# A change to a kernel

A Trainium2 kernel in raw Bass. Each change is traced through the code before it is run; then its result is given, and at the end why.

## The inputs

The reference program's inputs, by name, type and shape:

~~~text
x: float32 [1250, 512]
src: int32 [40000]
dst: int32 [40000]
L0_gnn_w_self: float32 [512, 512]
L0_gnn_w_neigh: float32 [512, 512]
L0_gnn_bias: float32 [512]
L0_gnn_gamma: float32 [512]
L0_gnn_beta: float32 [512]
L0_mix_w_qkv: float32 [512, 1536]
L0_mix_proj_mat: float32 [8, 64, 64]
L0_mix_w_proj: float32 [512, 512]
L0_mix_b_proj: float32 [512]
L0_ffn_ln_scale: float32 [512]
L0_ffn_ln_bias: float32 [512]
L0_ffn_shared_in_w: float32 [2048, 512]
L0_ffn_shared_out_w: float32 [512, 1024]
L0_ffn_shared_out_b: float32 [512]
L0_ffn_expert_in_w: float32 [2048, 512]
L0_ffn_expert_out_weight: float32 [8, 512, 1024]
L0_ffn_expert_out_bias: float32 [8, 512]
L0_ffn_group_gate_w: float32 [2, 512]
L0_ffn_expert_gate_w: float32 [8, 512]
L0_ffn_group_bias: float32 [2]
L0_ffn_expert_bias: float32 [8]
~~~

## The kernel

This version passes the check below. Parts that the changes do not touch are left out, as marked.

~~~python
from contextlib import ExitStack
import numpy as np
import concourse.bass as bass
from concourse import mybir
F32 = mybir.dt.float32
F16 = mybir.dt.float16
I32 = mybir.dt.int32
ALU = mybir.AluOpType
ACT = mybir.ActivationFunctionType
AX = mybir.AxisListType
NODES = 1250
EDGES = 40000
DIM = 512
HEADS = 8
HD = DIM // HEADS
HID = 1024
EXP = 8
EPG = 4
P = 125
TILES = NODES // P
C = DIM // 128
J = HID // 128
PAIRS = HEADS // 2
ETILES = EDGES // P
BLK = 125
NBLK = NODES // BLK
SUB = 25
SUBS = BLK // SUB
NSUB = NODES // SUB
CH = 8
KEYS = SUB * TILES
ROUNDS = ETILES // CH
EXTRA = NBLK * (ROUNDS - 1)
ITEMS = EXTRA + 1
FIX = NBLK - 1
KPH = 5
EARLY_K, EARLY_V = 8, 3
KEY_AT = {2: 8, 6: 9}
VAL_AT = {0: 3, 4: 4, 10: 5, 16: 6, 22: 7, 28: 8, 34: 9}
FOLD_AT = {12: 4, 15: 5, 18: 6, 21: 7}
NFIX = FIX * SUBS
EW = ETILES + CH * (ROUNDS + 1)
RING = 4
KRING = 4
ROUND = 1.5 * 2.0 ** 23
EPS = 1e-5
WS = 256.0
HS = 16.0
NSLOT = 8
NSTG = 2
GROUPS = [(0, 4), (4, 4), (8, 2)]
MEANS = [(0, 1, 2), (3, 4, 5), (6, 7), (8, 9)] + [()] * 8
PARTS = [(0, 112), (112, P)]
U_V, U_PROJ, U_SELF, U_NEIGH = 0, 1, 2, 3
U_EIN, U_SIN, U_EXP = 4, 8, 12
U_SOUT = U_EXP + 2 * EXP
UNITS = U_SOUT + 2
TOPK = 2
ST = 128
NT = (TOPK * NODES - EXP) // ST + EXP
NG = NT + 1
ROWW = 2 * HID
def unit_needs(u):
    if u < NSLOT - 2:
        return None
    old = u - NSLOT
    for last, what in ((-1, ("q_mm", 3 * PAIRS)), (U_V, ("kv_mm", TILES)), (U_PROJ, ("pr_mm", TILES)), (U_NEIGH, ("gn_mm", TILES)), (U_EIN + 3, ("eh_mm", 2 * TILES)),
                       (U_SIN + 3, ("h_mm", 3 * J))):
        if old <= last:
            return what
    return "expert", (old - U_EXP) // 2
def build(nc, a, out):
    with ExitStack() as ctx:
        def sb(name, shape, dt=F32):
            return ctx.enter_context(nc.sbuf_tensor(name, shape, dt))
        def sem(name):
            return ctx.enter_context(nc.semaphore(name))
        PS = ctx.enter_context(nc.psum_tensor("banks", [128, 8, 512], F32))
        ps = [PS[:, i, :] for i in range(8)]
# ... lines 80 to 82 left out
        xT = sb("xT", [128, 2, C, NODES], F16)
        nacc, nagg = 2 * NBLK * DIM, 2 * C * NODES
        big = sb("big", [128, nacc + nagg], F16)
        W = sb("W", [128, NSLOT, 2, 2048], F16)
        stg = sb("stg", [128, NSTG, 2048])
        aggacc = big[:, 0:nacc].bitcast(F32).rearrange("p (b d) -> p b d", b=NBLK)
        qphi = big[:, 0:2 * PAIRS * NODES].bitcast(F32).rearrange("p (r n) -> p r n", r=PAIRS)
        scr = big[:, nacc:nacc + nagg].bitcast(F32)
        aggT = big[:, nacc:nacc + nagg].rearrange("p (s c n) -> p s c n", s=2, c=C)
        hT = big[:, 0:2 * J * NODES].rearrange("p (s j n) -> p s j n", s=2, j=J)
        wqk = stg[:, :, :].rearrange("p u n -> p (u n)").rearrange("p (k n) -> p k n", k=8)
        Wqp = W[:, NSLOT - 2:NSLOT, :, :].rearrange("p k s (c n) -> p s k c n", c=C)
        mscr = xnf[:, :, :].rearrange("p t d -> p (t d)")
# ... lines 96 to 104 left out
        def scr_v(t):
            return stv[:, t % 2, :].rearrange("p (r n) -> p r n", r=PAIRS)
        def attn(t):
            return mscr[0:P, 512 * (t % 2):512 * (t % 2) + 512].rearrange("p (z n) -> p z n", z=2)
        def attT(t):
            return mscr[:, 1024 + 1000 * (t % 2):2024 + 1000 * (t % 2)].bitcast(F16)[:, 0:2 * C * P].rearrange(
                "p (s c n) -> p s c n", s=2, c=C)
# ... lines 112 to 116 left out
        kvbd = sb("kvbd", [128, PAIRS, 130])
# ... lines 118 to 132 left out
        L = sb("L", [P, TILES, 10])
# ... lines 134 to 162 left out
        CT = [half16[:, z * NODES:(z + 1) * NODES].rearrange("p (t d) -> p t d", t=TILES) for z in range(2)]
# ... lines 164 to 176 left out
        h_rows = nc.dram_tensor("h_rows", (NODES, ROWW), F16).ap()
        y_rows = nc.dram_tensor("y_rows", ((NT + 2) * ST, DIM), F32).ap()
        tok_of = nc.dram_tensor("tok_of", (NG * ST, 1), I32).ap()
# ... lines 180 to 187 left out
                 "k_mm", "kv_mm", "ring_free", "k_neg", "q_neg", "k_exp", "k_rel", "v_ev", "k_rdy", "kvacc_mm", "kvbd_rdy",
                 "q_mm", "q_exp", "q_rel", "q_rdy",
                 "at_mm", "at_z", "at_rdy", "tT_mm", "tT_h", "tT_rdy", "pr_mm", "pr_add",
                 "gn_mm", "gn_cp",
                 "y_rdy", "yT_mm", "yT_a", "yT_h", "yT_rdy", "gws_rdy", "v_ones", "gate_mm", "gt_req", "gt_exp", "cnt_rdy", "cntT_mm", "cntT_ev",
                 "eh_mm", "eh_silu", "eh_f", "eh_h", "eh_l", "rt_sel", "rt_mm", "tok_zero", "etab_rdy", "slots_rdy", "tok_put", "tok_ld",
                 "g_rdy", "turned", "hg_h", "hg_l", "me_mm", "y_cp", "y_st",
                 "h_mm", "h_silu", "h_f", "h_h", "h_rdy", "so_mm", "so_add", "yg_use", "stored")
        S = {n: sem(n) for n in names}
        hr_st = [sem(f"hr_st{i}") for i in range(2)]
        g_in = [sem(f"g_in{i}") for i in range(2)]
        yg_in = [sem(f"yg_in{i}") for i in range(4)]
        stg_in = [sem(f"stg_in{i}") for i in range(NSTG)]
        block = ctx.enter_context(nc.Block())
        kvb = [ps[3], ps[5]]
        qb = [ps[0], ps[1], ps[2], ps[4]]
        turned = [PS[:, 2 * z:2 * z + 2, :].rearrange("p b (j n) -> p (b j) n", n=ST) for z in range(2)]
        sobank = [ps[i] for i in (5, 6, 7, 0, 1, 2, 3, 4)]
        def late_units(e):
            return range(U_EXP + 2 * e + 6, min(U_EXP + 2 * e + 8, UNITS))
        @block.sync
        def _(sp):
            xv = a["x"].rearrange("(t p) d -> p t d", p=P)
            def rows_in(g):
                t0, nt = GROUPS[g]
                for p0, p1 in PARTS:
                    sp.dma_start(x[p0:p1, t0:t0 + nt, :], xv[p0:p1, t0:t0 + nt, :]).then_inc(S[f"ld_x{g}"], 16)
            rows_in(0)
            sp.dma_start(wqk[:, 0:4, :], a["wqkT"][:, 4:8, :]).then_inc(S["ld_wk"], 16)
            rows_in(1)
            sp.dma_start(scr[0:80, 3940:4440].bitcast(I32), a["dst"].rearrange("(p n) -> p n", p=80)).then_inc(S["ld_edges"], 16)
# ... lines 219 to 247 left out
        def _(pool):
            n_ch = [0]
            def link(ins):
                n_ch[0] += 1
                ins.then_inc(S["pool_ch"], 1)
                pool.wait_ge(S["pool_ch"], n_ch[0])
# ... lines 254 to 262 left out
            g.iota(scr[0:16, 1088:1089].bitcast(I32), pattern=[[1, 1]], base=0, channel_multiplier=1).then_inc(S["iota_rdy"], 1)
            g.iota(scr[0:NBLK, 1300:1300 + EXTRA].bitcast(I32), pattern=[[1, EXTRA]], base=0, channel_multiplier=0).then_inc(S["iota_rdy"], 1)
            link(g.memset(tri[:, :], 0.0))
            link(g.memset(ones[:, :], 1.0))
            link(g.memset(one[:, :], 1.0))
            g.affine_select(out=tri[:, :], in_=tri[:, :], compare_op=ALU.is_ge, fill=1.0, base=0,
                            pattern=[[-1, 128]], channel_multiplier=1).then_inc(S["pool_const"], 1)
            g.memset(kvbd[:, :, :], 0.0).then_inc(S["pool_const"], 1)
            g.memset(ones16[:, :], 1.0).then_inc(S["pool_const"], 1)
            g.iota(kbase[:, :].bitcast(I32), pattern=[[KEYS, NSUB]], base=0, channel_multiplier=0).then_inc(S["iota_rdy"], 1)
# ... lines 273 to 276 left out
            def rows_low(t):
                pool.wait_ge(S["xs_h"], t + 1)
                g.tensor_tensor(xs[:, 1, t, :], xn[:, t, :], xs[:, 0, t, :], ALU.subtract).then_inc(S["xs_l"], 1)
            for t in range(TILES):
                rows_low(t)
            for i in range(FIX):
# ... lines 283 to 289 left out
                pool.wait_ge(S["deg_a"], i + 1)
                g.tensor_tensor(degh[z], degs[z][:, 0:2 * BLK], degs[z][:, 2 * BLK:4 * BLK], ALU.add).then_inc(S["deg_b"], 1)
                pool.wait_ge(S["deg_b"], i + 1)
                g.tensor_tensor(degt[z], degh[z][:, 0:BLK], degh[z][:, BLK:2 * BLK], ALU.add).then_inc(S["deg_c"], 1)
                pool.wait_ge(S["deg_c"], i + 1)
                g.tensor_tensor(degt[z], degt[z], degs[z][:, 4 * BLK:5 * BLK], ALU.add).then_inc(S["deg_rdy"], 1)
            pool.wait_ge(S["ld_bp"], 16)
            pool.wait_ge(S["ring_free"], 1)
# ... lines 298 to 310 left out
            def gather(i):
                g.indirect_dma_start(hg[i % 2], None, h_rows, bass.IndirectOffsetOnAxis(ap=tokidx[:, i:i + 1], axis=0)
                                     ).then_inc(g_in[i % 2], 16)
            def gathered(i):
                pool.wait_ge(g_in[i % 2], 16 * (i // 2 + 1))
                pool.nop().then_inc(S["g_rdy"], 1)
# ... lines 317 to 353 left out
        def _(act):
            s = nc.scalar
            def unit(u):
                act.wait_ge(stg_in[u % NSTG], 16 * (u // NSTG + 1))
                what = unit_needs(u)
                if what and what[0] == "expert":
                    act.wait_ge(S["me_mm"], ends[what[1]] + 1)
                elif what:
                    act.wait_ge(S[what[0]], what[1])
                s.activation(W[:, u % NSLOT, 0, :], stg[:, u % NSTG, :], ACT.Copy, scale=WS).then_inc(S["w_h"], 1)
            sq = [0]
            def sqrts(t0, nt):
                sq[0] += 1
                act.wait_ge(S["sq_req"], sq[0])
                s.activation(rs[:, 1, t0:t0 + nt], rs[:, 0, t0:t0 + nt], ACT.Sqrt).then_inc(S["sq_done"], 1)
            def rows_high(t):
                act.wait_ge(S["xn_rdy"], t + 1)
                s.activation(xs[:, 0, t, :], xn[:, t, :], ACT.Copy).then_inc(S["xs_h"], 1)
            def xT_high(t):
                act.wait_ge(S["xT_mm"], t + 1)
                s.activation(xT[:, 0, :, t * P:(t + 1) * P], ps[t % 2][:, 0:C * P].rearrange("p (c n) -> p c n", c=C),
                             ACT.Copy).then_inc(S["xT_h"], 1)
            def wp_high(n, bank):
                k = (n + 4) % 8
                act.wait_ge(S["wp_mm"], n + 1)
                s.activation(Wqp[:, 0, k // 4, :, (k % 4) * 128:(k % 4) * 128 + 128],
                             bank.rearrange("p (c n) -> p c n", c=C), ACT.Copy, scale=WS).then_inc(S["wp_h"], 1)
            def key_phi(t):
                o = 1024 * (t % 2)
                act.wait_ge(S["k_mm"], t + 1)
                if t >= 2:
                    act.wait_ge(S["k_rdy"], t - 1)
                s.activation(ktmp[:, o:o + 512], ps[6][0:P, :], ACT.Relu, scale=-1 / WS).then_inc(S["k_neg"], 1)
                s.activation(ktmp[:, o + 512:o + 1024], ps[6][0:P, :], ACT.Relu, scale=1 / WS).then_inc(S["k_rel"], 1)
                act.wait_ge(S["k_neg"], t + 1)
                s.activation(ktmp[:, o:o + 512], ktmp[:, o:o + 512], ACT.Exp, scale=-1.0).then_inc(S["k_exp"], 1)
            def value_out(t):
                act.wait_ge(S["kv_mm"], t + 1)
                if t == 0:
                    act.wait_ge(S["xs_l"], 7)
                if t >= 2:
                    act.wait_ge(S["kvacc_mm"], t - 1)
                s.activation(scr_v(t)[:, :, 0:128], ps[7][0:P, :].rearrange("p (r n) -> p r n", r=PAIRS), ACT.Copy,
                             scale=1 / WS).then_inc(S["v_ev"], 1)
            act.wait_ge(S["pool_bd"], 1)
            for h in range(HEADS):
                r, o = h // 2, HD * (h % 2)
                act.dma_start(projbd[o:o + HD, r, o:o + HD], a["proj_mat"][h]).then_inc(S["ld_bd"], 16)
            act.wait_ge(S["pool_const"], 1)
            s.activation(ident16[:, :], ident[:, :], ACT.Copy).then_inc(S["id_rdy"], 1)
            sqrts(*GROUPS[0])
            xT_high(0)
# ... lines 406 to 440 left out
            def counts_out(i, q):
                n = min(2, SUBS - 2 * q)
                s.activation(CT[i % 2][:, :, 2 * SUB * q:2 * SUB * q + SUB * n],
                             ps[q][:, 0:n * KEYS].rearrange("p (d t) -> p t d", t=TILES), ACT.Copy).then_inc(S["ct_rdy"], 1)
            def aggregate_out(i):
                act.wait_ge(S["agg_mm"], i + 1)
                if i == 3:
                    act.wait_ge(S["k_rdy"], TILES)
                s.activation(aggacc[0:BLK, i, :], ps[4][0:BLK, :], ACT.Copy).then_inc(S["agg_ev"], 1)
            for g in range(NFIX):
                i, j = g // SUBS, g % SUBS
                if j in (1, 3, 4):
                    act.wait_ge(S["oh_used"], g + 1)
                    if j == 1 and i >= 2:
                        act.wait_ge(S["agg_mm"], i - 1)
                        act.wait_ge(S["deg_a"], i - 1)
                    counts_out(i, j // 2)
                if j == 4 and i:
                    aggregate_out(i - 1)
                if g in KEY_AT:
                    key_phi(KEY_AT[g])
                if g in VAL_AT:
                    value_out(VAL_AT[g])
                if g in FOLD_AT:
                    wp_high(FOLD_AT[g], ps[6])
            aggregate_out(FIX - 1)
            act.wait_ge(S["tab_rdy"], 1)
            items = act.value_load(tab[0:1, 2 * ITEMS:2 * ITEMS + 1], min_val=1, max_val=ITEMS)
            with act.Fori(0, items) as i:
                for q in range(3):
                    n = min(2, SUBS - 2 * q)
                    act.wait_ge(S["x_used"], i * SUBS + min(2 * q + 2, SUBS))
                    s.activation(CT[0][:, :, 2 * SUB * q:2 * SUB * q + SUB * n],
                                 ps[q][:, 0:n * KEYS].rearrange("p (d t) -> p t d", t=TILES), ACT.Copy).then_inc(S["x_ct"], 1)
            act.wait_ge(S["kvacc_mm"], TILES)
            act.dma_start(bproj[:, :], a["b_proj"].to_broadcast([P, DIM])).then_inc(S["ld_bp"], 16)
            def means_T(b):
                act.wait_ge(S["aT_mm"], b + 1)
                s.activation(aggT[:, 0, :, b * BLK:(b + 1) * BLK], ps[6 + b % 2][:, 0:C * BLK].rearrange("p (c n) -> p c n", c=C),
                             ACT.Copy).then_inc(S["aT_h"], 1)
            n = 0
            for t0, nt in GROUPS:
                for r in range(PAIRS):
                    o, w = 1024 * (n % 2), nt * P
                    act.wait_ge(S["q_mm"], n + 1)
                    if n >= 2:
                        act.wait_ge(S["q_rdy"], n - 1)
                    s.activation(mscr[:, o:o + w], qb[n % 4][:, 0:w], ACT.Relu, scale=-1 / WS).then_inc(S["q_neg"], 1)
                    s.activation(mscr[:, o + 512:o + 512 + w], qb[n % 4][:, 0:w], ACT.Relu, scale=1 / WS).then_inc(S["q_rel"], 1)
                    act.wait_ge(S["q_neg"], n + 1)
                    s.activation(mscr[:, o:o + w], mscr[:, o:o + w], ACT.Exp, scale=-1.0).then_inc(S["q_exp"], 1)
                    for b in (range(3), range(3, NBLK))[n] if n < 2 else ():
                        means_T(b)
                    if n in (4, 8):
                        unit(n // 4)
                    n += 1
            for t in range(TILES):
                act.wait_ge(S["tT_mm"], t + 1)
                if t >= 2:
                    act.wait_ge(S["pr_mm"], t - 1)
                s.activation(attT(t)[:, 0], ps[6 + t % 2][:, 0:C * P].rearrange("p (c n) -> p c n", c=C), ACT.Copy).then_inc(S["tT_h"], 1)
                if 1 <= t <= 6:
                    unit(2 + t)
            def gnn_out(t):
                act.wait_ge(S["gn_mm"], t + 1)
                s.copy(xn[:, t, :], ps[t % 4][0:P, :]).then_inc(S["gn_cp"], 1)
            def yT_high(n):
                (t0, nt), c = GROUPS[n // C], n % C
                o, w = 512 * (n % 2), nt * P
                act.wait_ge(S["yT_mm"], n + 1)
                if n >= 2:
                    act.wait_ge(S["yT_rdy"], n - 1)
                s.activation(ysc[:, o:o + w], ps[6 + n % 2][:, 0:w], ACT.Identity, scale=lnsb[:, 0, c:c + 1],
                             bias=lnsb[:, 1, c:c + 1]).then_inc(S["yT_a"], 1)
                act.wait_ge(S["yT_a"], n + 1)
                s.activation(xT[:, 0, c, t0 * P:t0 * P + w], ysc[:, o:o + w], ACT.Copy).then_inc(S["yT_h"], 1)
            def hid_e(t, us=(0, 1)):
                for u in us:
                    n = 2 * t + u
                    act.wait_ge(S["eh_mm"], n + 1)
                    if n >= 2:
                        act.wait_ge(S["eh_f"], n - 1)
                    s.activation(mscr[0:P, 512 * u:512 * (u + 1)], ps[2 * u][0:P, :], ACT.Silu, scale=1 / WS).then_inc(S["eh_silu"], 1)
                    act.wait_ge(S["eh_f"], n + 1)
                    if t >= 2 and u == 0:
                        act.wait_ge(hr_st[t % 2], 16 * (t // 2))
                    s.activation(hrow[t % 2][:, 512 * u:512 * (u + 1)], mscr[0:P, 1024 + 512 * u:1536 + 512 * u],
                                 ACT.Copy).then_inc(S["eh_h"], 1)
            act.wait_ge(S["tok_zero"], 2)
            act.dma_start(tok_of.rearrange("(p i) o -> p (i o)", p=128), zero_i[:, :]).then_inc(S["y_st"], 16)
# ... lines 531 to 569 left out
            act.wait_ge(S["gt_req"], 1)
            s.activation(gt[:, 1], gt[:, 0], ACT.Exp).then_inc(S["gt_exp"], 1)
            for t in range(5, TILES):
                hid_e(t)
# ... lines 574 to 579 left out
            for t0, nt in GROUPS:
                w = nt * P
                for j in range(J):
# ... lines 583 to 585 left out
                    s.activation(mscr[:, 512 * (n % 2):512 * (n % 2) + w], ps[2 * (n % 2)][:, 0:w], ACT.Silu,
                                 scale=1 / WS).then_inc(S["h_silu"], 1)
                    act.wait_ge(S["h_f"], n + 1)
                    s.activation(hT[:, 0, j, t0 * P:t0 * P + w], mscr[:, 1024 + 512 * (n % 2):1024 + 512 * (n % 2) + w],
                                 ACT.Copy).then_inc(S["h_h"], 1)
                    n += 1
                    if n % 4 == 0 and n <= 16:
# ... lines 593 to 596 left out
            def high(i):
                act.wait_ge(S["turned"], i + 1)
                s.activation(hgT[:, bass.ds(i % 2, 1), 0].rearrange("p z j n -> p (z j) n"), turned[0], ACT.Copy).then_inc(S["hg_h"], 1)
            def result(i):
                act.wait_ge(S["me_mm"], i + 1)
                act.wait_ge(S["y_st"], 16 * i + 16)
                s.activation(yb, ps[4][:, :], ACT.Copy).then_inc(S["y_cp"], 1)
                act.wait_ge(S["y_cp"], i + 1)
                act.dma_start(y_rows[bass.ds(i * ST, ST), :], yb).then_inc(S["y_st"], 16)
# ... lines 606 to 619 left out
        def _(dve):
# ... lines 621 to 623 left out
            def link(ins):
                n_ch[0] += 1
                ins.then_inc(S["dve_ch"], 1)
                dve.wait_ge(S["dve_ch"], n_ch[0])
            def unit(u):
                dve.wait_ge(S["w_h"], u + 1)
                v.scalar_tensor_tensor(out=W[:, u % NSLOT, 1, :], in0=stg[:, u % NSTG, :], scalar=WS,
                                       in1=W[:, u % NSLOT, 0, :], op0=ALU.mult, op1=ALU.subtract).then_inc(S["w_rdy"], 1)
            sq = [0]
            def rsqrt(k, var, eps, t0, nt):
                r = [rs[:, j, t0:t0 + nt] for j in range(8)]
                link(v.tensor_scalar(r[0], var, eps, None, ALU.add))
                sq[0] += 1
                v.tensor_scalar(r[2], r[0], -0.5, None, ALU.mult).then_inc(S["sq_req"], 1)
                dve.wait_ge(S["sq_done"], sq[0])
                link(v.reciprocal(r[3], r[1]))
                link(v.tensor_tensor(r[4], r[3], r[3], ALU.mult))
                link(v.tensor_tensor(r[4], r[4], r[2], ALU.mult))
                link(v.scalar_tensor_tensor(out=r[k], in0=r[4], scalar=1.5, in1=r[3], op0=ALU.add, op1=ALU.mult))
            def stats(src, t0, nt, ready=None):
                for t in range(t0, t0 + nt):
                    if ready is not None:
                        dve.wait_ge(S[ready], t + 1)
                    ins = v.bn_stats(st[:, t, :], src[:, t, :])
                link(ins)
                for t in range(t0, t0 + nt):
                    ins = v.bn_aggr(mv[:, t, :], st[:, t, :])
                link(ins)
            def norm(g):
                t0, nt = GROUPS[g]
                dve.wait_ge(S[f"ld_x{g}"], 16 * len(PARTS))
                stats(x, t0, nt)
                rsqrt(5, mv[:, t0:t0 + nt, 1], EPS, t0, nt)
                for t in range(t0, t0 + nt):
                    v.tensor_scalar(xn[:, t, :], x[:, t, :], mv[:, t, 0:1], rs[:, 5, t:t + 1], ALU.subtract,
                                    ALU.mult).then_inc(S["xn_rdy"], 1)
            def xT_low(t):
                dve.wait_ge(S["xT_h"], t + 1)
                v.tensor_tensor(xT[:, 1, :, t * P:(t + 1) * P], ps[t % 2][:, 0:C * P].rearrange("p (c n) -> p c n", c=C),
                                xT[:, 0, :, t * P:(t + 1) * P], ALU.subtract).then_inc(S["xT_rdy"], 1)
            def wp_low(n, bank):
                k = (n + 4) % 8
                sl = slice((k % 4) * 128, (k % 4) * 128 + 128)
                dve.wait_ge(S["wp_h"], n + 1)
                v.scalar_tensor_tensor(out=Wqp[:, 1, k // 4, :, sl], in0=bank.rearrange("p (c n) -> p c n", c=C), scalar=WS,
                                       in1=Wqp[:, 0, k // 4, :, sl], op0=ALU.mult, op1=ALU.subtract).then_inc(S["wp_rdy"], 1)
            def key_sum(t):
                o = 1024 * (t % 2)
                dve.wait_ge(S["k_exp"], t + 1)
                if t >= KPH:
                    dve.wait_ge(S["kvacc_mm"], t - KPH + 1)
                elif t:
                    dve.wait_ge(S["xs_l"], t)
                v.scalar_tensor_tensor(out=kph[t % KPH], in0=ktmp[:, o:o + 512], scalar=1.0, in1=ktmp[:, o + 512:o + 1024],
                                       op0=ALU.mult, op1=ALU.add).then_inc(S["k_rdy"], 1)
# ... lines 679 to 751 left out
            def start_of(g):
                return dve.value_load(first[0:1, g:g + 1], min_val=0, max_val=ETILES)
            def keys(g, k0):
                v.tensor_tensor(srel[g % KRING], srcP[:, bass.ds(k0, CH)], kbase[:, 0:1].to_broadcast([P, CH]), ALU.add)
                v.tensor_tensor(krel[g % KRING], keyT[:, bass.ds(k0, CH)], kbase[:, g:g + 1].to_broadcast([P, CH]),
                                ALU.subtract).then_inc(S["key_rdy"], 1)
            def onehots(z, k):
                wide = [P, CH // 2, KEYS, 2]
                v.tensor_tensor(oht[z % RING], iotaK.unsqueeze(1).to_broadcast(wide),
                                krel[k].rearrange("p (a b) -> p a b", b=2).unsqueeze(2).to_broadcast(wide), ALU.is_equal)
                wide = [P, CH // 2, 128, 2]
                return v.tensor_tensor(ohp[z % RING], iotaP.unsqueeze(1).to_broadcast(wide),
                                       srel[k].rearrange("p (a b) -> p a b", b=2).unsqueeze(2).to_broadcast(wide), ALU.is_equal)
# ... lines 765 to 778 left out
            def extras_table():
                dve.wait_ge(S["ex_sum"], 2)
                v.memset(tab[0:1, 0:1], 0)
                v.memset(tab[0:1, ITEMS:ITEMS + 1], NBLK - 1)
                v.tensor_copy(tab[0:1, 1:ITEMS], ps[2][0:1, 0:EXTRA])
                v.tensor_copy(tab[0:1, ITEMS + 1:2 * ITEMS], ps[4][0:1, 0:EXTRA])
                link(v.tensor_reduce(scr[0:1, 2640:2641], rounds, AX.X, ALU.add))
                v.tensor_scalar(tab[0:1, 2 * ITEMS:2 * ITEMS + 1], scr[0:1, 2640:2641], 1.0, None, ALU.add).then_inc(S["tab_rdy"], 1)
# ... lines 787 to 792 left out
            for g in range(NFIX):
# ... lines 794 to 803 left out
                if g == 0:
                    dve.wait_ge(S["ex_col"], 1)
                    v.tensor_copy(scr[0:NBLK, 2632:2633], ps[4][0:NBLK, 0:1]).then_inc(S["ex_col"], 1)
                    key_sum(6)
                if g == 1:
# ... lines 809 to 815 left out
                if g - 4 in FOLD_AT:
                    wp_low(FOLD_AT[g - 4], ps[6])
            v.memset(aggacc[0:BLK, FIX, :], 0.0).then_inc(S["x_add"], 1)
            v.memset(cntacc[:, :], 0.0).then_inc(S["x_add"], 1)
            items = dve.value_load(tab[0:1, 2 * ITEMS:2 * ITEMS + 1], min_val=1, max_val=ITEMS)
            with dve.Fori(0, items) as i:
# ... lines 822 to 841 left out
                dve.wait_ge(S["agg_ev"], FIX)
                v.tensor_tensor(aggacc[0:BLK, bass.ds(b, 1), :], ps[4][0:BLK, :].unsqueeze(1), aggacc[0:BLK, bass.ds(b, 1), :], ALU.add).then_inc(S["x_add"], 1)
                v.tensor_tensor(cntacc[:, bass.ds(b, 1)], cntacc[:, bass.ds(b, 1)], kvb[0][0:BLK, 420:421], ALU.add).then_inc(S["x_add"], 1)
                dve.wait_ge(S["x_add"], i * 2 + 2 + 2)
            dve.wait_ge(S["deg_mm"], FIX)
            link(v.tensor_tensor(cntacc[:, 0:FIX], kvb[0][0:BLK, 400:400 + FIX], cntacc[:, 0:FIX], ALU.add))
            v.memset(tab[0:1, 0:1], 0).then_inc(S["ring_free"], 1)
            link(v.tensor_scalar(cntacc[:, :], cntacc[:, :], 1.0, None, ALU.max))
            link(v.reciprocal(cntacc[:, :], cntacc[:, :]))
            for b in range(NBLK):
                v.tensor_scalar(aggacc[0:BLK, b, :], aggacc[0:BLK, b, :], cntacc[:, b:b + 1], None, ALU.mult).then_inc(S["an_rdy"], 1)
            def means_T(b):
                dve.wait_ge(S["aT_h"], b + 1)
                v.tensor_tensor(aggT[:, 1, :, b * BLK:(b + 1) * BLK], ps[6 + b % 2][:, 0:C * BLK].rearrange("p (c n) -> p c n", c=C),
                                aggT[:, 0, :, b * BLK:(b + 1) * BLK], ALU.subtract).then_inc(S["aT_rdy"], 1)
            for b in range(NBLK):
                means_T(b)
            n = 0
            for t0, nt in GROUPS:
                for r in range(PAIRS):
                    o, w = 1024 * (n % 2), nt * P
                    dve.wait_ge(S["q_exp"], n + 1)
                    v.scalar_tensor_tensor(out=qphi[:, r, t0 * P:t0 * P + w], in0=mscr[:, o:o + w], scalar=1.0,
                                           in1=mscr[:, o + 512:o + 512 + w], op0=ALU.mult, op1=ALU.add).then_inc(S["q_rdy"], 1)
                    n += 1
                    if n in (5, 9):
                        unit(n // 4)
                    if n == 2:
                        dve.wait_ge(S["kvacc_mm"], TILES)
                        for z in range(2):
                            kv2 = kvb[z][:, 0:258].rearrange("p (r n) -> p r n", r=2)
                            for h in range(2):
                                q = slice(HD * h, HD * h + HD)
                                v.tensor_copy(kvbd[q, 2 * z:2 * z + 2, HD * h:HD * h + HD], kv2[q, :, HD * h:HD * h + HD]).then_inc(S["kvbd_rdy"], 1)
                                v.tensor_copy(kvbd[q, 2 * z:2 * z + 2, 128 + h:129 + h], kv2[q, :, 128:129]).then_inc(S["kvbd_rdy"], 1)
            def att(t):
                for z in range(2):
                    pa = ps[2 * (t % 2) + z][0:P, 0:260].rearrange("p (r n) -> p r n", r=2)
                    zz = rs[:, 6 + t % 2, 4 * z:4 * z + 4].rearrange("p (r h) -> p r h", r=2)
                    if z == 0:
                        dve.wait_ge(S["at_mm"], t + 1)
                    v.reciprocal(zz, pa[:, :, 128:130]).then_inc(S["at_z"], 1)
                for z in range(2):
                    dve.wait_ge(S["at_z"], 2 * t + z + 1)
                    if t >= 2 and z == 0:
                        dve.wait_ge(S["tT_mm"], t - 1)
                    pa = ps[2 * (t % 2) + z][0:P, 0:260].rearrange("p (r n) -> p r n", r=2)
                    zz = rs[:, 6 + t % 2, 4 * z:4 * z + 4].rearrange("p (r h) -> p r h", r=2)
                    v.tensor_tensor(attn(t)[:, z].rearrange("p (r h n) -> p r h n", r=2, h=2),
                                    pa[:, :, 0:128].rearrange("p r (h n) -> p r h n", h=2),
                                    zz.unsqueeze(3).to_broadcast([P, 2, 2, HD]), ALU.mult).then_inc(S["at_rdy"], 1)
            def attT_low(t):
                dve.wait_ge(S["tT_h"], t + 1)
                v.tensor_tensor(attT(t)[:, 1], ps[6 + t % 2][:, 0:C * P].rearrange("p (c n) -> p c n", c=C), attT(t)[:, 0],
                                ALU.subtract).then_inc(S["tT_rdy"], 1)
            def mix_add(t):
                dve.wait_ge(S["pr_mm"], t + 1)
                dve.wait_ge(S["bp_add"], t + 1)
                v.scalar_tensor_tensor(out=x[:, t, :], in0=ps[4 + t % 2][0:P, :], scalar=1 / WS, in1=x[:, t, :],
                                       op0=ALU.mult, op1=ALU.add).then_inc(S["pr_add"], 1)
            def constants():
# ... lines 903 to 915 left out
                v.scalar_tensor_tensor(out=ob16, in0=ob16, scalar=tri[0:18, 9:10], in1=ob[:, :], op0=ALU.mult, op1=ALU.add)
            dve.wait_ge(S["q_rdy"], 3 * PAIRS)
            for t in range(TILES + 2):
                if t < TILES:
# ... lines 920 to 956 left out
            def yT_low(n):
                (t0, nt), c = GROUPS[n // C], n % C
                o, w = 512 * (n % 2), nt * P
                dve.wait_ge(S["yT_h"], n + 1)
                v.tensor_tensor(xT[:, 1, c, t0 * P:t0 * P + w], ysc[:, o:o + w], xT[:, 0, c, t0 * P:t0 * P + w],
                                ALU.subtract).then_inc(S["yT_rdy"], 1)
            def hid_e(t, us=(0, 1)):
                for u in us:
                    n = 2 * t + u
                    dve.wait_ge(S["eh_silu"], n + 1)
                    if n >= 2:
                        dve.wait_ge(S["eh_l"], n - 1)
                    v.scalar_tensor_tensor(out=mscr[0:P, 1024 + 512 * u:1536 + 512 * u], in0=ps[2 * u + 1][0:P, :], scalar=HS / WS,
                                           in1=mscr[0:P, 512 * u:512 * (u + 1)], op0=ALU.mult, op1=ALU.mult).then_inc(S["eh_f"], 1)
            dve.wait_ge(S["pr_add"], TILES)
            gnn_norm(a0, n0)
# ... lines 973 to 1001 left out
            def G(k):
                return gt[:, k]
            def bc(ap):
                return ap.to_broadcast([P, TILES, EPG])
# ... lines 1006 to 1125 left out
        def _(pe):
            te = nc.tensor
            def split3(dst, lhs, rhs, n, first, last, between=None):
                for c in range(n):
                    for k, (sl, sr) in enumerate(((0, 0), (0, 1), (1, 0))):
                        ins = te.matmul(dst, lhs(sl, c), rhs(sr, c), start=(first and c == 0 and k == 0),
                                        stop=(last and c == n - 1 and k == 2))
                        if between is not None:
                            between(3 * c + k)
                return ins
            def add_bias(dst):
                te.matmul(dst, ones16[0:2, 0:P], rows16[:, :], start=True, stop=False)
            def unitv(u):
                return lambda s, c: W[:, (u + c // 4) % NSLOT, s, (c % 4) * 512:(c % 4) * 512 + 512]
            def turn_x(t):
                pe.wait_ge(S["xn_rdy"], t + 1)
                if t >= 2:
                    pe.wait_ge(S["xT_rdy"], t - 1)
                for c in range(C):
                    ins = te.transpose(ps[t % 2][:, c * P:(c + 1) * P], xn[:, t, c * 128:(c + 1) * 128], ident[0:P, 0:P])
                ins.then_inc(S["xT_mm"], 1)
            def fold(n, bank):
                k = (n + 4) % 8
                for c in range(C):
                    ins = te.matmul(bank[:, c * 128:(c + 1) * 128], wqk[:, n, c * 128:(c + 1) * 128], projbd[:, k % 4, :],
                                    start=True, stop=True)
                ins.then_inc(S["wp_mm"], 1)
            def count(q, h, z, ready):
                for a in range(CH // 2):
                    for b in range(2):
                        ins = te.matmul(ps[q][:, h * KEYS:(h + 1) * KEYS], ohp[z][:, a, :, b], oht[z][:, a, :, b],
                                        start=(a == 0 and b == 0), stop=(a == CH // 2 - 1 and b == 1))
                ins.then_inc(ready, 1)
            def spread(z, ts=range(TILES)):
                for t in ts:
                    for s in range(2):
                        ins = te.matmul(ps[4][0:BLK, :], CT[z][0:P, t, :], xs[:, s, t, :], start=(t == 0 and s == 0), stop=(t == TILES - 1 and s == 1))
                return ins
            def degrees(i):
                pe.wait_ge(S["deg_rdy"], i + 1)
                te.matmul(kvb[0][0:BLK, 400 + i:401 + i], degt[i % 2], ones16[0:P, 0:1], start=False, stop=True, skip_group_check=True).then_inc(S["deg_mm"], 1)
            def xl(t):
                return lambda s, c: xT[:, s, c, t * P:(t + 1) * P]
            def kvacc(t):
                if t == 0:
                    pe.wait_ge(S["v_ones"], 1)
                pe.wait_ge(S["k_rdy"], t + 1)
                pe.wait_ge(S["v_ev"], t + 1)
                for r in range(PAIRS):
                    ins = te.matmul(kvb[r // 2][:, (r % 2) * 129:(r % 2) * 129 + 129], kph[t % KPH][:, r * 128:(r + 1) * 128],
                                    scr_v(t)[:, r, :], start=(t == 0 and r % 2 == 0), stop=(t == TILES - 1), skip_group_check=True)
                ins.then_inc(S["kvacc_mm"], 1)
            def keys_mm(t):
                pe.wait_ge(S["xT_rdy"], t + 1)
                if t == 0:
                    pe.wait_ge(S["wp_rdy"], 4)
                else:
                    pe.wait_ge(S["k_rel"], t)
                split3(ps[6][0:P, :], xl(t), lambda s, c: Wqp[:, s, 1, c, :], C, True, True).then_inc(S["k_mm"], 1)
            def values_mm(t):
                if t == 0:
                    pe.wait_ge(S["w_rdy"], U_V + 1)
                else:
                    pe.wait_ge(S["v_ev"], t)
                split3(ps[7][0:P, :], xl(t), unitv(U_V), C, True, True).then_inc(S["kv_mm"], 1)
            pe.wait_ge(S["pool_const"], 1)
            turn_x(0)
# ... lines 1193 to 1198 left out
            turn_x(3)
            pe.wait_ge(S["wp_rdy"], 1)
            fold(2, ps[2])
            pe.wait_ge(S["wp_rdy"], 2)
            fold(3, ps[7])
            keys_mm(0)
# ... lines 1205 to 1214 left out
            keys_mm(5)
            pe.wait_ge(S["wp_rdy"], 4)
            values_mm(0)
            pe.wait_ge(S["rng_T"], 1)
# ... lines 1219 to 1223 left out
            te.matmul(ps[4][0:1, 0:NSUB], scr[0:NSUB, 2600:2601], ident[0:NSUB, 0:NSUB], start=True, stop=True)
            te.matmul(ps[4][0:1, 64:64 + NSUB], scr[0:NSUB, 2602:2603], ident[0:NSUB, 0:NSUB], start=True, stop=True).then_inc(S["rng_S"], 1)
            kvacc(0)
            kvacc(1)
# ... lines 1228 to 1230 left out
            pe.wait_ge(S["ex_row"], 2)
            te.matmul(ps[4][0:NBLK, 0:1], scr[0:1, 2610:2610 + NBLK], one[0:1, 0:1], start=True, stop=True).then_inc(S["ex_col"], 1)
            keys_mm(7)
            kvacc(2)
            pe.wait_ge(S["xT_rdy"], TILES)
            for g in range(NFIX):
# ... lines 1237 to 1243 left out
                if g == 0:
                    pe.wait_ge(S["ex_col"], 2)
                    te.matmul(ps[4][0:NBLK, 0:1], tri[0:NBLK, 0:NBLK], scr[0:NBLK, 2632:2633], start=True, stop=True).then_inc(S["ex_pre"], 1)
                if g == 1:
                    pe.wait_ge(S["ex_sum"], 1)
                    te.matmul(ps[2][0:1, 0:EXTRA], ones[0:NBLK, 0:1], mk1, start=True, stop=True)
                    te.matmul(ps[4][0:1, 0:EXTRA], ones[0:NBLK, 0:1], mk0, start=True, stop=True).then_inc(S["ex_sum"], 1)
                if i:
                    if j == 0:
# ... lines 1253 to 1262 left out
                    keys_mm(KEY_AT[g])
                if g in VAL_AT:
                    values_mm(VAL_AT[g])
                if g - 1 in VAL_AT:
                    kvacc(VAL_AT[g - 1])
                if g in FOLD_AT:
                    if g == 12:
                        pe.wait_ge(S["ld_wq"], 16)
                        pe.wait_ge(S["k_rel"], TILES)
                    pe.wait_ge(S["wp_rdy"], FOLD_AT[g])
                    fold(FOLD_AT[g], ps[6])
            pe.wait_ge(S["ct_rdy"], 3 * FIX)
            pe.wait_ge(S["agg_ev"], FIX - 1)
            spread((FIX - 1) % 2).then_inc(S["agg_mm"], 1)
            degrees(FIX - 1)
            pe.wait_ge(S["tab_rdy"], 1)
            pe.wait_ge(S["agg_ev"], FIX)
            items = pe.value_load(tab[0:1, 2 * ITEMS:2 * ITEMS + 1], min_val=1, max_val=ITEMS)
            with pe.Fori(0, items) as i:
                for j in range(SUBS):
                    pe.wait_ge(S["x_oh"], i * SUBS + (j + 1))
                    count(j // 2, j % 2, (NFIX + j) % RING, S["x_used"])
                pe.wait_ge(S["x_ct"], i * 3 + 3)
                pe.wait_ge(S["x_add"], i * 2 + 2)
                spread(0)
                for t in range(TILES):
                    ins = te.matmul(kvb[0][0:BLK, 420:421], CT[0][0:P, t, :], ones16[0:P, 0:1], start=(t == 0), stop=(t == TILES - 1))
                ins.then_inc(S["x_mm"], 1)
            def means_T(b):
                pe.wait_ge(S["an_rdy"], b + 1)
                if b >= 2:
                    pe.wait_ge(S["aT_rdy"], b - 1)
                for c in range(C):
                    ins = te.transpose(ps[6 + b % 2][:, c * BLK:(c + 1) * BLK], aggacc[0:BLK, b, c * 128:(c + 1) * 128], ident[0:BLK, 0:BLK])
                ins.then_inc(S["aT_mm"], 1)
            pe.wait_ge(S["wp_rdy"], 8)
            n = 0
            for t0, nt in GROUPS:
                for r in range(PAIRS):
                    if n >= 4:
                        pe.wait_ge(S["q_rel"], n - 3)
                    split3(qb[n % 4][:, 0:nt * P], lambda s, c: Wqp[:, s, 0, c, r * 128:(r + 1) * 128],
                           lambda s, c: xT[:, s, c, t0 * P:(t0 + nt) * P], C, True, True).then_inc(S["q_mm"], 1)
                    for b in MEANS[n]:
                        means_T(b)
                    n += 1
            pe.wait_ge(S["kvbd_rdy"], 8)
            def att(t):
                for g, (t0, nt) in enumerate(GROUPS):
                    if t == t0:
                        pe.wait_ge(S["q_rdy"], PAIRS * (g + 1))
                if t < 2:
                    pe.wait_ge(S["q_rel"], 3 * PAIRS - 2 + 2 * t)
                if t >= 2:
                    pe.wait_ge(S["at_rdy"], 2 * (t - 1))
                for r in range(PAIRS):
                    ins = te.matmul(ps[2 * (t % 2) + r // 2][0:P, (r % 2) * 130:(r % 2) * 130 + 130],
                                    qphi[:, r, t * P:(t + 1) * P], kvbd[:, r, :], start=True, stop=True)
                ins.then_inc(S["at_mm"], 1)
            def att_turn(t):
                pe.wait_ge(S["at_rdy"], 2 * t + 2)
                if t >= 2:
                    pe.wait_ge(S["tT_rdy"], t - 1)
                for c in range(C):
                    ins = te.transpose(ps[6 + t % 2][:, c * P:(c + 1) * P], attn(t)[:, c // 2, (c % 2) * 128:(c % 2) * 128 + 128],
                                       ident[0:P, 0:P])
                ins.then_inc(S["tT_mm"], 1)
            def project(t):
                pe.wait_ge(S["tT_rdy"], t + 1)
                if t >= 2:
                    pe.wait_ge(S["pr_add"], t - 1)
                split3(ps[4 + t % 2][0:P, :], lambda s, c: attT(t)[:, s, c, :], unitv(U_PROJ), C, True, True).then_inc(S["pr_mm"], 1)
            pe.wait_ge(S["w_rdy"], U_PROJ + 1)
            for t in range(TILES + 2):
# ... lines 1337 to 1342 left out
            def gnn(t):
                if t >= 4:
                    pe.wait_ge(S["gn_cp"], t - 3)
                d = ps[t % 4][0:P, :]
                add_bias(d)
                split3(d, xl(t), unitv(U_SELF), C, False, False)
                split3(d, lambda s, c: aggT[:, s, c, t * P:(t + 1) * P], unitv(U_NEIGH), C, False, True).then_inc(S["gn_mm"], 1)
            def yT(n):
                (t0, nt), c = GROUPS[n // C], n % C
                pe.wait_ge(S["y_rdy"], t0 + nt)
                if n >= 2:
                    pe.wait_ge(S["yT_a"], n - 1)
                for t in range(t0, t0 + nt):
                    ins = te.transpose(ps[6 + n % 2][:, (t - t0) * P:(t - t0 + 1) * P], xn[:, t, c * 128:(c + 1) * 128], ident[0:P, 0:P])
                ins.then_inc(S["yT_mm"], 1)
            def gate(n):
                t, c, part = n // (2 * C), n // 2 % C, n % 2
                w = 20 - 10 * part
                ins = te.matmul(ps[5][0:P, 20 * t:20 * t + w], xl(t)(part, c), gws[:, c].rearrange("p s n -> p (s n)")[:, 0:w],
                                start=(c == 0 and part == 0), stop=(c == C - 1 and part == 1), skip_group_check=True)
                if n == 2 * C * TILES - 1:
                    ins.then_inc(S["gate_mm"], 1)
            def hid_e(t, us=(0, 1), gates=False):
                def between(m):
                    for n in (2 * m, 2 * m + 1):
                        if n < 2 * C * TILES:
                            gate(n)
                for u in us:
# ... lines 1371 to 1377 left out
                    ins.then_inc(S["eh_mm"], 1)
            pe.wait_ge(S["aT_rdy"], NBLK)
            pe.wait_ge(S["w_rdy"], U_NEIGH + 1)
            pe.wait_ge(S["gws_rdy"], 1)
# ... lines 1382 to 1430 left out
            def turn(rows):
                for s in range(2):
                    for j in range(J):
                        ins = te.matmul(turned[s][:, j, :], rows(s * HID + j * 128), ident16[:, :], start=True, stop=True)
                ins.then_inc(S["turned"], 1)
# ... lines 1436 to 1474 left out
    def rows(w):
        return np.transpose(np.reshape(w, (-1, 128, w.shape[1])), (1, 0, 2))
    def units(w):
        w = rows(w)
        return [np.reshape(w[:, c:c + 4], (128, 2048)) for c in range(0, w.shape[1], 4)]
# ... lines 1480 to 1500 left out
def kernel(**inputs):
# ... lines 1502 to 1505 left out
    for name, w in arrays(**inputs).items():
        w = np.ascontiguousarray(w)
        given[f"in_{name}"] = w
        aps[name] = nc.dram_tensor(f"in_{name}", w.shape, mybir.dt.from_np(w.dtype), kind="ExternalInput").ap()
    out = nc.dram_tensor("out_x", (NODES, DIM), F32, kind="ExternalOutput").ap()
# ... lines 1511 to 1514 left out
~~~

## The check

Each version is built for the chip and then run in the instruction-level simulator with its race detector on. The run must end, and the outputs must be finite and agree with the reference within bounds. A version can fail by a data race, a semaphore race, a deadlock, NaN or inf, wrong values, a read of memory that it has not written, or a refusal by the build. The simulator fills memory that was never written with NaN and refuses most reads of bytes that still belong to an earlier tile.

## Change 1, to the kernel above

~~~diff
--- before.py
+++ after.py
@@ -49,7 +49,9 @@
 NSLOT = 8
 NSTG = 2
 GROUPS = [(0, 4), (4, 4), (8, 2)]
-MEANS = [(0, 1, 2), (3, 4, 5), (6, 7), (8, 9)] + [()] * 8
+MEANS = [()] * 5 + [(0, 1, 2), (3, 4, 5), (6, 7), (8, 9)] + [()] * 3
+QLEAD = 4
+QUNITS = [(t0, nt, r) for t0, nt in GROUPS for r in range(PAIRS)]
 PARTS = [(0, 112), (112, P)]
 U_V, U_PROJ, U_SELF, U_NEIGH = 0, 1, 2, 3
 U_EIN, U_SIN, U_EXP = 4, 8, 12
@@ -200,7 +202,7 @@
         stg_in = [sem(f"stg_in{i}") for i in range(NSTG)]
         block = ctx.enter_context(nc.Block())
         kvb = [ps[3], ps[5]]
-        qb = [ps[0], ps[1], ps[2], ps[4]]
+        qb = [ps[6], ps[7], ps[6], ps[7]] + 2 * [ps[0], ps[1], ps[2], ps[4]]
         turned = [PS[:, 2 * z:2 * z + 2, :].rearrange("p b (j n) -> p (b j) n", n=ST) for z in range(2)]
         sobank = [ps[i] for i in (5, 6, 7, 0, 1, 2, 3, 4)]
         def late_units(e):
@@ -464,6 +466,23 @@
                 if g in FOLD_AT:
                     wp_high(FOLD_AT[g], ps[6])
             aggregate_out(FIX - 1)
+            def means_T(b):
+                act.wait_ge(S["aT_mm"], b + 1)
+                s.activation(aggT[:, 0, :, b * BLK:(b + 1) * BLK], ps[6 + b % 2][:, 0:C * BLK].rearrange("p (c n) -> p c n", c=C),
+                             ACT.Copy).then_inc(S["aT_h"], 1)
+            def query_phi(n):
+                o, w = 1024 * (n % 4), QUNITS[n][1] * P
+                act.wait_ge(S["q_mm"], n + 1)
+                if n == 0:
+                    act.wait_ge(S["kvacc_mm"], TILES)
+                if n >= 4:
+                    act.wait_ge(S["q_rdy"], n - 3)
+                s.activation(mscr[:, o:o + w], qb[n][:, 0:w], ACT.Relu, scale=-1 / WS).then_inc(S["q_neg"], 1)
+                s.activation(mscr[:, o + 512:o + 512 + w], qb[n][:, 0:w], ACT.Relu, scale=1 / WS).then_inc(S["q_rel"], 1)
+                act.wait_ge(S["q_neg"], n + 1)
+                s.activation(mscr[:, o:o + w], mscr[:, o:o + w], ACT.Exp, scale=-1.0).then_inc(S["q_exp"], 1)
+            for n in range(QLEAD):
+                query_phi(n)
             act.wait_ge(S["tab_rdy"], 1)
             items = act.value_load(tab[0:1, 2 * ITEMS:2 * ITEMS + 1], min_val=1, max_val=ITEMS)
             with act.Fori(0, items) as i:
@@ -474,26 +493,12 @@
                                  ps[q][:, 0:n * KEYS].rearrange("p (d t) -> p t d", t=TILES), ACT.Copy).then_inc(S["x_ct"], 1)
             act.wait_ge(S["kvacc_mm"], TILES)
             act.dma_start(bproj[:, :], a["b_proj"].to_broadcast([P, DIM])).then_inc(S["ld_bp"], 16)
-            def means_T(b):
-                act.wait_ge(S["aT_mm"], b + 1)
-                s.activation(aggT[:, 0, :, b * BLK:(b + 1) * BLK], ps[6 + b % 2][:, 0:C * BLK].rearrange("p (c n) -> p c n", c=C),
-                             ACT.Copy).then_inc(S["aT_h"], 1)
-            n = 0
-            for t0, nt in GROUPS:
-                for r in range(PAIRS):
-                    o, w = 1024 * (n % 2), nt * P
-                    act.wait_ge(S["q_mm"], n + 1)
-                    if n >= 2:
-                        act.wait_ge(S["q_rdy"], n - 1)
-                    s.activation(mscr[:, o:o + w], qb[n % 4][:, 0:w], ACT.Relu, scale=-1 / WS).then_inc(S["q_neg"], 1)
-                    s.activation(mscr[:, o + 512:o + 512 + w], qb[n % 4][:, 0:w], ACT.Relu, scale=1 / WS).then_inc(S["q_rel"], 1)
-                    act.wait_ge(S["q_neg"], n + 1)
-                    s.activation(mscr[:, o:o + w], mscr[:, o:o + w], ACT.Exp, scale=-1.0).then_inc(S["q_exp"], 1)
-                    for b in (range(3), range(3, NBLK))[n] if n < 2 else ():
-                        means_T(b)
-                    if n in (4, 8):
-                        unit(n // 4)
-                    n += 1
+            for n in range(QLEAD, 3 * PAIRS):
+                query_phi(n)
+                for b in MEANS[n]:
+                    means_T(b)
+                if n in (5, 9):
+                    unit(n // 4)
             for t in range(TILES):
                 act.wait_ge(S["tT_mm"], t + 1)
                 if t >= 2:
@@ -854,26 +859,24 @@
                 dve.wait_ge(S["aT_h"], b + 1)
                 v.tensor_tensor(aggT[:, 1, :, b * BLK:(b + 1) * BLK], ps[6 + b % 2][:, 0:C * BLK].rearrange("p (c n) -> p c n", c=C),
                                 aggT[:, 0, :, b * BLK:(b + 1) * BLK], ALU.subtract).then_inc(S["aT_rdy"], 1)
-            for b in range(NBLK):
-                means_T(b)
-            n = 0
-            for t0, nt in GROUPS:
-                for r in range(PAIRS):
-                    o, w = 1024 * (n % 2), nt * P
-                    dve.wait_ge(S["q_exp"], n + 1)
-                    v.scalar_tensor_tensor(out=qphi[:, r, t0 * P:t0 * P + w], in0=mscr[:, o:o + w], scalar=1.0,
-                                           in1=mscr[:, o + 512:o + 512 + w], op0=ALU.mult, op1=ALU.add).then_inc(S["q_rdy"], 1)
-                    n += 1
-                    if n in (5, 9):
-                        unit(n // 4)
-                    if n == 2:
-                        dve.wait_ge(S["kvacc_mm"], TILES)
-                        for z in range(2):
-                            kv2 = kvb[z][:, 0:258].rearrange("p (r n) -> p r n", r=2)
-                            for h in range(2):
-                                q = slice(HD * h, HD * h + HD)
-                                v.tensor_copy(kvbd[q, 2 * z:2 * z + 2, HD * h:HD * h + HD], kv2[q, :, HD * h:HD * h + HD]).then_inc(S["kvbd_rdy"], 1)
-                                v.tensor_copy(kvbd[q, 2 * z:2 * z + 2, 128 + h:129 + h], kv2[q, :, 128:129]).then_inc(S["kvbd_rdy"], 1)
+            for n in range(3 * PAIRS):
+                (t0, nt, r), o = QUNITS[n], 1024 * (n % 4)
+                w = nt * P
+                dve.wait_ge(S["q_exp"], n + 1)
+                v.scalar_tensor_tensor(out=qphi[:, r, t0 * P:t0 * P + w], in0=mscr[:, o:o + w], scalar=1.0,
+                                       in1=mscr[:, o + 512:o + 512 + w], op0=ALU.mult, op1=ALU.add).then_inc(S["q_rdy"], 1)
+                for b in MEANS[n]:
+                    means_T(b)
+                if n in (6, 10):
+                    unit(n // 4)
+                if n == 3:
+                    dve.wait_ge(S["kvacc_mm"], TILES)
+                    for z in range(2):
+                        kv2 = kvb[z][:, 0:258].rearrange("p (r n) -> p r n", r=2)
+                        for h in range(2):
+                            q = slice(HD * h, HD * h + HD)
+                            v.tensor_copy(kvbd[q, 2 * z:2 * z + 2, HD * h:HD * h + HD], kv2[q, :, HD * h:HD * h + HD]).then_inc(S["kvbd_rdy"], 1)
+                            v.tensor_copy(kvbd[q, 2 * z:2 * z + 2, 128 + h:129 + h], kv2[q, :, 128:129]).then_inc(S["kvbd_rdy"], 1)
             def att(t):
                 for z in range(2):
                     pa = ps[2 * (t % 2) + z][0:P, 0:260].rearrange("p (r n) -> p r n", r=2)
@@ -1275,6 +1278,21 @@
             pe.wait_ge(S["agg_ev"], FIX - 1)
             spread((FIX - 1) % 2).then_inc(S["agg_mm"], 1)
             degrees(FIX - 1)
+            def query_mm(n):
+                t0, nt, r = QUNITS[n]
+                if n == 0:
+                    pe.wait_ge(S["wp_rdy"], 8)
+                    pe.wait_ge(S["k_rel"], TILES)
+                if n == 1:
+                    pe.wait_ge(S["v_ev"], TILES)
+                if n in (2, 3):
+                    pe.wait_ge(S["q_rel"], n - 1)
+                if n >= 8:
+                    pe.wait_ge(S["q_rel"], n - 3)
+                split3(qb[n][:, 0:nt * P], lambda s, c: Wqp[:, s, 0, c, r * 128:(r + 1) * 128],
+                       lambda s, c: xT[:, s, c, t0 * P:(t0 + nt) * P], C, True, True).then_inc(S["q_mm"], 1)
+            for n in range(QLEAD):
+                query_mm(n)
             pe.wait_ge(S["tab_rdy"], 1)
             pe.wait_ge(S["agg_ev"], FIX)
             items = pe.value_load(tab[0:1, 2 * ITEMS:2 * ITEMS + 1], min_val=1, max_val=ITEMS)
@@ -1295,17 +1313,10 @@
                 for c in range(C):
                     ins = te.transpose(ps[6 + b % 2][:, c * BLK:(c + 1) * BLK], aggacc[0:BLK, b, c * 128:(c + 1) * 128], ident[0:BLK, 0:BLK])
                 ins.then_inc(S["aT_mm"], 1)
-            pe.wait_ge(S["wp_rdy"], 8)
-            n = 0
-            for t0, nt in GROUPS:
-                for r in range(PAIRS):
-                    if n >= 4:
-                        pe.wait_ge(S["q_rel"], n - 3)
-                    split3(qb[n % 4][:, 0:nt * P], lambda s, c: Wqp[:, s, 0, c, r * 128:(r + 1) * 128],
-                           lambda s, c: xT[:, s, c, t0 * P:(t0 + nt) * P], C, True, True).then_inc(S["q_mm"], 1)
-                    for b in MEANS[n]:
-                        means_T(b)
-                    n += 1
+            for n in range(QLEAD, 3 * PAIRS):
+                query_mm(n)
+                for b in MEANS[n]:
+                    means_T(b)
             pe.wait_ge(S["kvbd_rdy"], 8)
             def att(t):
                 for g, (t0, nt) in enumerate(GROUPS):
~~~

### Trace

1. The diff, hunk by hunk.
   - Constants: `MEANS` moves to indices 5 to 8. `QLEAD = 4` and `QUNITS` (12 tuples) are new.
   - `qb`: now 12 entries, banks 6,7,6,7, then 0,1,2,4 twice.
   - ACT: `means_T` moves up. `query_phi(n)` works on `mscr` at `1024 * (n % 4)`. Queries 0 to 3 run before the extras loop and 4 to 11 after it, with means and `unit` at n = 5 and 9.
   - DVE: the loop `for b in range(NBLK): means_T(b)` before the query sums is removed. Means now follow sums 5 to 8, units come at 6 and 10, and the `kvbd` copies at 3.
   - PE: `query_mm` 0 to 3 run before the extras loop. The later loop runs 4 to 11, with means after 5 to 8.

2. Indices. `MEANS` has 5 + 4 + 3 = 12 entries covering b = 0..9 once each. `QUNITS` has 3 × 4 = 12. `unit(n // 4)` gives 1 and 2 on ACT (n = 5, 9) and 1 and 2 on DVE (n = 6, 10). These counts agree.

3. Banks 6 and 7 for the lead. `query_mm(0)` waits `k_rel` 10, the last key reader of `ps[6]`. The last fold reader of `ps[6]` is covered by `wp_rdy` 8. `query_mm(1)` waits `v_ev` 10 for `ps[7]`. n = 2 waits `q_rel` 1 and n = 3 waits `q_rel` 2. ACT issues both Relus in order, the strict FIFO the Trainium skill gives for ScalarE, so `q_rel` stands behind `q_neg`. These lines close it.

4. Banks after the extras loop. n = 4..6 use `ps[0]`, `ps[1]`, `ps[2]`; the extras counts there were read by ACT before `x_ct`, and PE waits `x_ct` at `i * 3 + 3` before `spread(0)`. n = 8 waits `q_rel` 5, n = 9 waits 6, n = 11 waits 8, each one the previous user of its bank. n = 7 uses `ps[4]`, which DVE reads in the loop; PE has already passed `an_rdy` in `means_T(0)` at n = 5, and DVE increments that after its loop. Closed.

5. Does `means_T(0)` on PE overwrite `ps[6]` while ACT still reads query 2? ACT finishes queries 0 to 3 before its extras loop, and PE's `spread(0)` needs `x_ct` from that loop. Closed by `pe.wait_ge(S["x_ct"], i * 3 + 3)`.

6. `mscr`, now columns 0 to 4095, is `xnf`, tiles 0 to 7. `query_phi(0)` waits `kvacc_mm` 10, so keys and values have been consumed, and `q_mm` 1, which comes after all of PE's transposes of `xn`. `rows_low` reads of tiles 4 to 7 need `xs_l`; the final `spread` reads every `xs[:, 1, t]`, but its `xs_l` wait lies in left-out lines, as do some scratch placements. Slot reuse: n = 4 waits `q_rdy` 1, n = 11 waits `q_rdy` 8, right for four slots. Nothing printed shows a fault here.

7. Can the waits form a cycle? DVE sum 0 comes after its extras loop, and ACT's first four queries need no `q_rdy`. At n = 4, ACT waits `q_rdy` 1, which DVE gives from `q_exp` 1. At n = 5: PE issues query 5, then transposes 0 and 1; transpose 2 waits `aT_rdy` 1. ACT finishes `query_phi(5)` and does `means_T(0)`; DVE finishes sum 5 and gives `aT_rdy` 1. Transpose 3, after query 6, waits `aT_rdy` 2, also given in DVE's n = 5 group. The last group, n = 8, waits `aT_rdy` 7 and 8, given by the means at n = 7. No cycle.

8. The removed DVE loop. It had every mean finished before the first `qphi` write. Where does `qphi` lie?
   - `aggacc = big[:, 0:nacc].bitcast(F32)`, nacc = 2 · 10 · 512 = 10240 halves, so block b is fp32 columns 512b to 512b + 511.
   - `qphi = big[:, 0:2 * PAIRS * NODES].bitcast(F32)`, 10000 halves, so pair r starts at fp32 column 1250r.
   Both start at byte 0 of `big`. The sum for n = 0 writes columns 0 to 499, which is inside block 0 of `aggacc`. n = 1 writes 1250 to 1749 (blocks 2 and 3), n = 2 writes 2500 to 2999 (blocks 4 and 5), n = 3 writes 3750 to 4249 (blocks 7 and 8), and n = 4 writes 500 to 999 (blocks 0 and 1).

9. Is the read of block 0 ordered against the write at n = 0?
   - Reader: PE `te.transpose(ps[6 + b % 2]..., aggacc[0:BLK, b, ...])`, b = 0, after `query_mm(5)`. Its own wait is `an_rdy` 1. `query_mm(4)` and `query_mm(5)` have no wait at all.
   - Writer: DVE `scalar_tensor_tensor(out=qphi[:, r, ...])`, n = 0, with only `q_exp` 1, which ACT gave before the extras loop.
   The write follows the last `an_rdy` increment on DVE, but PE needs only the first. PE does not wait for `q_rdy`, and DVE does not wait for `aT_mm` or `aT_h` before n = 5. Neither access waits for the other. Formerly `dve.wait_ge(S["aT_h"], b + 1)` for all ten b stood before the write.

10. Block 2, for comparison. Its transpose waits `aT_rdy` 1, which DVE gives after sums 0 to 5. Block 2 occupies columns 1024 to 1535, and n = 1 has already put query features in 1250 to 1535. That order is fixed, and the mean is wrong on every schedule. The values stay finite.

11. `kvbd` copies at n = 3: `kvacc_mm` 10 is waited there and PE still waits `kvbd_rdy` 8 before `att`. Closed.

12. Weighing. Steps 8 and 9 show an overlap of `qphi` with `aggacc` that no semaphore orders; the race detector should meet it at DVE sum 0 against the PE transpose of block 0. Step 10 gives certain wrong values too, but those would only show in the comparison at the end, after the race. The forecast is a data race.

Verdict before the run: it fails with a data race (chance of passing: 3 in 100).

### Result

The version failed with a data race.

~~~text
RaceCondition: Single-core race (core 0)
WRITE(big) without proper synchronization with prior op WRITE(big) which is DVE instruction #335, but this WRITE is only synchronized with DVE instructions through #334.
Prior Instruction I-3635 : DVE TensorScalarPtr wait:S[dve_ch]>=54 out=[dt.float32@big_set:[[10120, 125], [1, 512]]] in=[dt.float32@big_set:[[10120, 125], [1, 512]], dt.float32@etabs_set+1140:[[1250, 125], [1, 1]]] op0=AluOpType.mult reverse0=False op1=AluOpType.bypass reverse1=False apply_transpose=False is_tensor_scalar_addr=False is_scalar_tensor_tensor=False is_tensor_tensor_scan=False negate_second_output=False  update:S[an_rdy]++1
Current Instruction I-3646 : DVE TensorScalarPtr wait:S[q_exp]>=1 out=[dt.float32@big_set:[[10120, 128], [1, 500]]] in=[dt.float32@xn_set:[[5120, 128], [1, 500]], 1, dt.float32@xn_set+512:[[5120, 128], [1, 500]]] op0=AluOpType.mult reverse0=False op1=AluOpType.add reverse1=False apply_transpose=False is_tensor_scalar_addr=False is_scalar_tensor_tensor=True is_tensor_tensor_scan=False negate_second_output=False  update:S[q_rdy]++1
~~~

## Trying a fix

Steps 8 and 9 found it: I-3646, sum 0 into `qphi`, overwrites block 0 of `aggacc`, written by I-3635 (DVE #335; synchronized through #334). All ten `aT_h` waits must precede sum 0; ACT's means must then precede `query_phi(4)`, which waits `q_rdy` 1.

~~~diff
--- before.py
+++ after.py
@@ -50,5 +50,5 @@
 NSTG = 2
 GROUPS = [(0, 4), (4, 4), (8, 2)]
-MEANS = [()] * 5 + [(0, 1, 2), (3, 4, 5), (6, 7), (8, 9)] + [()] * 3
+MEANS = [()] * 4 + [(0, 1, 2), (3, 4, 5), (6, 7), (8, 9)] + [()] * 4
 QLEAD = 4
 QUNITS = [(t0, nt, r) for t0, nt in GROUPS for r in range(PAIRS)]
@@ -494,8 +494,8 @@
             act.wait_ge(S["kvacc_mm"], TILES)
             act.dma_start(bproj[:, :], a["b_proj"].to_broadcast([P, DIM])).then_inc(S["ld_bp"], 16)
+            for b in range(NBLK):
+                means_T(b)
             for n in range(QLEAD, 3 * PAIRS):
                 query_phi(n)
-                for b in MEANS[n]:
-                    means_T(b)
                 if n in (5, 9):
                     unit(n // 4)
@@ -860,4 +860,6 @@
                 v.tensor_tensor(aggT[:, 1, :, b * BLK:(b + 1) * BLK], ps[6 + b % 2][:, 0:C * BLK].rearrange("p (c n) -> p c n", c=C),
                                 aggT[:, 0, :, b * BLK:(b + 1) * BLK], ALU.subtract).then_inc(S["aT_rdy"], 1)
+            for b in range(NBLK):
+                means_T(b)
             for n in range(3 * PAIRS):
                 (t0, nt, r), o = QUNITS[n], 1024 * (n % 4)
@@ -866,6 +868,4 @@
                 v.scalar_tensor_tensor(out=qphi[:, r, t0 * P:t0 * P + w], in0=mscr[:, o:o + w], scalar=1.0,
                                        in1=mscr[:, o + 512:o + 512 + w], op0=ALU.mult, op1=ALU.add).then_inc(S["q_rdy"], 1)
-                for b in MEANS[n]:
-                    means_T(b)
                 if n in (6, 10):
                     unit(n // 4)
~~~

The tenth `aT_h` on DVE follows every `aT_mm`, and so every `an_rdy` and transpose, which orders all of `aggacc` before `qphi`. PE issues queries 4 to 7 among the means without waiting; query 8 needs `q_rel` 5, reached after ACT's means. No cycle appears, and the four leading queries stay. The remaining risk is a left-out user of the wider `mscr` slots or of the staging units, which the early race could have hidden. Chance of passing: 87 in 100.

The patched version passed the check.

The pass confirms that the order closes the fault: a cure, though no run tested a hunk alone, and it was not run on a chip. "All ten `aT_h` waits must precede sum 0" overstates: sum 0 touches block 0 alone, so `aT_h` 1 would order it, and sums 1, 2 and 3 need 4, 6 and 9. Given up: sums 0 to 5 ahead of the means.

## Why change 1 failed

`aggacc` and `qphi` are two views of the same bytes, so each query sum needs a semaphore path behind the last use of the blocks it overwrites. The message does not accept DVE issue order for two writes.

Before the change `dve.wait_ge(S["aT_h"], b + 1)` for all ten b gave that path: `aT_h` follows `aT_mm`, which follows `an_rdy`. `q_exp` 1, given before the extras loop, says nothing of the multiplies.

The other two hunks fit the waits to the restored loop. With ACT's means left behind `query_phi(4)`, ACT would wait `q_rdy` 1 while DVE waits `aT_h`. With change 1's `MEANS`, PE's query 8 would wait `q_rel` 5 before blocks 8 and 9.

On a chip the code order does harm whatever becomes of the write pair: block 2's transpose waits `aT_rdy` 1, given after sum 1 has overwritten columns 1250 to 1535.

The trace in hindsight. The forecast of a data race was right. Steps 8 and 9 decided it.

Step 12 is false in "at DVE sum 0 against the PE transpose of block 0": the reported prior is a DVE multiply. Step 9 has the gap behind it, "The write follows the last `an_rdy` increment on DVE": the write is only issued after it, and its sole wait is `q_exp` 1.

Step 1 is loose in "with means and `unit` at n = 5 and 9": on ACT the means came after queries 5 to 8, and only the units at 5 and 9. Step 10 recounts correctly. Its second fault is absent from the patched version, whose sums follow all ten means.

Step 6 rested partly on left-out lines; the patched version keeps those `mscr` accesses, and its pass settles the doubt for the checker.

To carry over. When a loop moves past a write to an aliased SBUF buffer, list every earlier writer and reader of those bytes, the same engine's included, and find the semaphore path (or, on the same engine, the explicit drain) that orders each; the message here did not accept DVE issue order for two writes.
